# Placement of the expert-output combine steps (and the gathers tied to them) across the late attention steps of the static schedule

A Trainium2 kernel in raw Bass, reviewed for correctness before it was run.

## The reference

~~~python
import numpy as np
import jax
import jax.numpy as jnp
def _softmax(x, axis=-1):
    return jax.nn.softmax(x, axis=axis)
def _gelu(x):
    return jax.nn.gelu(x, approximate=True)
def _silu(x):
    return jax.nn.silu(x)
def _sigmoid(x):
    return jax.nn.sigmoid(x)
def _layernorm(x, axis=-1, eps=1e-05):
    m = jnp.mean(x, axis=axis, keepdims=True)
    v = jnp.var(x, axis=axis, keepdims=True)
    return (x - m) / jnp.sqrt(v + eps)
def _scatter_add(tgt, idx, src, axis=0):
    return tgt.at[idx].add(src)
def _segment_sum(src, seg, n):
    return jax.ops.segment_sum(src, seg, n)
kernel_name = 'mk_prb_d1_jaxref_r8_28bbe6'
def setup_inputs(seed: int=0):
    np.random.seed(seed)
    _w = jnp.asarray
    def _L0_attn_setup():
        import jax, jax.numpy as jnp
        import numpy as np
        D_MODEL = 256
        NUM_HEADS = 16
        THETA = 10000.0
        def _rope(t, cos, sin):
            x_even = t[..., 0::2]
            x_odd = t[..., 1::2]
            rot = jnp.stack((-x_odd, x_even), axis=-1).reshape(t.shape)
            return t * cos + rot * sin
        key = jax.random.key(seed)
        ks = jax.random.split(key, 5)
        bs, S, d = (4, 256, D_MODEL)
        std = (2.0 / (d + d)) ** 0.5
        x = jax.random.normal(ks[0], (bs, S, d), dtype=jnp.float32)
        wq = jax.random.normal(ks[1], (d, d), dtype=jnp.float32) * std
        wk = jax.random.normal(ks[2], (d, d), dtype=jnp.float32) * std
        wv = jax.random.normal(ks[3], (d, d), dtype=jnp.float32) * std
        wo = jax.random.normal(ks[4], (d, d), dtype=jnp.float32) * std
        return {'x': x, 'wq': wq, 'wk': wk, 'wv': wv, 'wo': wo}
    _L0_attn_in = _L0_attn_setup()
    def _L0_ffn_setup():
        import jax, jax.numpy as jnp
        import numpy as np
        E, K, H, I = (64, 6, 256, 176)
        NS = 2
        IS = NS * I
        CAP = 32
        T_TOKENS = (1, 128)
        SCALE = 0.02
        def _moe_infer(x, gate_w, w_gate, w_up, w_down):
            T = x.shape[0]
            TK = T * K
            logits = x @ gate_w.T
            scores = jax.nn.softmax(logits, axis=-1)
            topk_w, topk_i = jax.lax.top_k(scores, K)
            flat_i = topk_i.reshape(-1)
            flat_w = topk_w.reshape(-1)
            token_ids = jnp.arange(TK, dtype=jnp.int32) // K
            order = jnp.argsort(flat_i)
            sorted_e = flat_i[order]
            counts = jnp.bincount(flat_i, length=E)
            starts = jnp.concatenate([jnp.zeros((1,), counts.dtype), jnp.cumsum(counts)[:-1]])
            pos_sorted = jnp.arange(TK) - starts[sorted_e]
            pos = jnp.zeros((TK,), jnp.int32).at[order].set(pos_sorted.astype(jnp.int32))
            valid = pos < CAP
            slot = jnp.where(valid, pos, CAP)
            buf = jnp.zeros((E, CAP + 1, H), x.dtype).at[flat_i, slot].set(x[token_ids])
            g = jnp.einsum('ech,ehi->eci', buf, w_gate)
            u = jnp.einsum('ech,ehi->eci', buf, w_up)
            y = jnp.einsum('eci,eih->ech', jax.nn.silu(g) * u, w_down)
            out_slots = y[flat_i, slot] * (flat_w * valid)[:, None]
            return out_slots.reshape(T, K, H).sum(axis=1)
        key = jax.random.key(seed)
        ks = jax.random.split(key, 8)
        f32 = jnp.float32
        return {'hidden_states': jax.random.normal(ks[0], (*T_TOKENS, H), f32), 'gate_w': jax.random.normal(ks[1], (E, H), f32) * SCALE, 'w_gate': jax.random.normal(ks[2], (E, H, I), f32) * SCALE, 'w_up': jax.random.normal(ks[3], (E, H, I), f32) * SCALE, 'w_down': jax.random.normal(ks[4], (E, I, H), f32) * SCALE, 'sw_gate': jax.random.normal(ks[5], (H, IS), f32) * SCALE, 'sw_up': jax.random.normal(ks[6], (H, IS), f32) * SCALE, 'sw_down': jax.random.normal(ks[7], (IS, H), f32) * SCALE}
    _L0_ffn_in = _L0_ffn_setup()
    _d = {'L0_attn_x': _L0_attn_in['x'], 'L0_attn_wq': _L0_attn_in['wq'], 'L0_attn_wk': _L0_attn_in['wk'], 'L0_attn_wv': _L0_attn_in['wv'], 'L0_attn_wo': _L0_attn_in['wo'], 'L0_ffn_gate_w': _L0_ffn_in['gate_w'], 'L0_ffn_w_gate': _L0_ffn_in['w_gate'], 'L0_ffn_w_up': _L0_ffn_in['w_up'], 'L0_ffn_w_down': _L0_ffn_in['w_down'], 'L0_ffn_sw_gate': _L0_ffn_in['sw_gate'], 'L0_ffn_sw_up': _L0_ffn_in['sw_up'], 'L0_ffn_sw_down': _L0_ffn_in['sw_down']}
    _x0 = _d['L0_attn_x']
    _d['L0_attn_x'] = jax.random.normal(jax.random.fold_in(jax.random.key(seed), 1), (4, 512, 256), dtype=_x0.dtype)
    del _x0
    return _d
def reference(L0_attn_x, L0_attn_wq, L0_attn_wk, L0_attn_wv, L0_attn_wo, L0_ffn_gate_w, L0_ffn_w_gate, L0_ffn_w_up, L0_ffn_w_down, L0_ffn_sw_gate, L0_ffn_sw_up, L0_ffn_sw_down):
    def _L0_attn_ref(x, wq, wk, wv, wo):
        import jax, jax.numpy as jnp
        import numpy as np
        D_MODEL = 256
        NUM_HEADS = 16
        THETA = 10000.0
        def _rope(t, cos, sin):
            x_even = t[..., 0::2]
            x_odd = t[..., 1::2]
            rot = jnp.stack((-x_odd, x_even), axis=-1).reshape(t.shape)
            return t * cos + rot * sin
        bs, S, d = x.shape
        H = NUM_HEADS
        dk = d // H
        q = (x @ wq.T).reshape(bs, S, H, dk).transpose(0, 2, 1, 3)
        k = (x @ wk.T).reshape(bs, S, H, dk).transpose(0, 2, 1, 3)
        v = (x @ wv.T).reshape(bs, S, H, dk).transpose(0, 2, 1, 3)
        half = dk // 2
        inv_freq = THETA ** (-2.0 * jnp.arange(half, dtype=jnp.float32) / dk)
        pos = jnp.arange(S, dtype=jnp.float32)
        ang = pos[:, None] * inv_freq[None, :]
        cos = jnp.repeat(jnp.cos(ang), 2, axis=-1)
        sin = jnp.repeat(jnp.sin(ang), 2, axis=-1)
        q = _rope(q, cos, sin)
        k = _rope(k, cos, sin)
        scale = 1.0 / jnp.sqrt(jnp.asarray(dk, dtype=x.dtype))
        attn = jnp.einsum('bhqd,bhkd->bhqk', q, k) * scale
        causal = jnp.tril(jnp.ones((S, S), dtype=bool))
        attn = jnp.where(causal, attn, -jnp.inf)
        probs = jax.nn.softmax(attn, axis=-1)
        out = jnp.einsum('bhqk,bhkd->bhqd', probs, v)
        out = out.transpose(0, 2, 1, 3).reshape(bs, S, d)
        return out @ wo.T
    def _L0_ffn_ref(hidden_states, gate_w, w_gate, w_up, w_down, sw_gate, sw_up, sw_down):
        import jax, jax.numpy as jnp
        import numpy as np
        E, K, H, I = (64, 6, 256, 176)
        NS = 2
        IS = NS * I
        CAP = 32
        T_TOKENS = (1, 128)
        SCALE = 0.02
        def _moe_infer(x, gate_w, w_gate, w_up, w_down):
            T = x.shape[0]
            TK = T * K
            logits = x @ gate_w.T
            scores = jax.nn.softmax(logits, axis=-1)
            topk_w, topk_i = jax.lax.top_k(scores, K)
            flat_i = topk_i.reshape(-1)
            flat_w = topk_w.reshape(-1)
            token_ids = jnp.arange(TK, dtype=jnp.int32) // K
            order = jnp.argsort(flat_i)
            sorted_e = flat_i[order]
            counts = jnp.bincount(flat_i, length=E)
            starts = jnp.concatenate([jnp.zeros((1,), counts.dtype), jnp.cumsum(counts)[:-1]])
            pos_sorted = jnp.arange(TK) - starts[sorted_e]
            pos = jnp.zeros((TK,), jnp.int32).at[order].set(pos_sorted.astype(jnp.int32))
            valid = pos < CAP
            slot = jnp.where(valid, pos, CAP)
            buf = jnp.zeros((E, CAP + 1, H), x.dtype).at[flat_i, slot].set(x[token_ids])
            g = jnp.einsum('ech,ehi->eci', buf, w_gate)
            u = jnp.einsum('ech,ehi->eci', buf, w_up)
            y = jnp.einsum('eci,eih->ech', jax.nn.silu(g) * u, w_down)
            out_slots = y[flat_i, slot] * (flat_w * valid)[:, None]
            return out_slots.reshape(T, K, H).sum(axis=1)
        orig_shape = hidden_states.shape
        x = hidden_states.reshape(-1, orig_shape[-1])
        y = _moe_infer(x, gate_w, w_gate, w_up, w_down).reshape(orig_shape)
        shared = jax.nn.silu(hidden_states @ sw_gate) * (hidden_states @ sw_up) @ sw_down
        return y + shared
    x = L0_attn_x
    xn = _layernorm(x, axis=-1)
    x = x + _L0_attn_ref(xn, L0_attn_wq, L0_attn_wk, L0_attn_wv, L0_attn_wo) + _L0_ffn_ref(xn, L0_ffn_gate_w, L0_ffn_w_gate, L0_ffn_w_up, L0_ffn_w_down, L0_ffn_sw_gate, L0_ffn_sw_up, L0_ffn_sw_down)
    return x
_drawn_inputs = setup_inputs
def setup_inputs(seed=0):
    import zlib
    import numpy as np
    out = dict(_drawn_inputs(seed))
    spreads = {}
    factors = {'L0_ffn_gate_w': 8.0,
     'L0_ffn_w_gate': 8.0,
     'L0_ffn_w_up': 8.0,
     'L0_ffn_w_down': 8.0,
     'L0_ffn_sw_gate': 2.924,
     'L0_ffn_sw_up': 2.894,
     'L0_ffn_sw_down': 2.888}
    for name, (base, spread) in spreads.items():
        noise = np.random.default_rng([zlib.crc32(name.encode()), seed]).standard_normal(out[name].shape)
        drawn = base * np.exp(spread * noise) if base else spread * noise
        out[name] = jnp.asarray(drawn.astype(out[name].dtype))
    for name, factor in factors.items():
        out[name] = (out[name] * factor).astype(out[name].dtype)
    return out
~~~

## The kernel before

This version passed the check below.

Parts that the change does not touch are left out, as marked.

~~~python
from contextlib import ExitStack
import concourse.bass as bass
from concourse import mybir
ALU = mybir.AluOpType
ACT = mybir.ActivationFunctionType
AX = mybir.AxisListType
F32 = mybir.dt.float32
BF16 = mybir.dt.bfloat16
U32 = mybir.dt.uint32
P = 128
B, S, D = 4, 512, 256
T = B * S
NC = T // P
CB = S // P
H, DK = 16, 16
HB = P // DK
E, TOPK, CAP, I = 64, 6, 32, 176
IH = I // 2
IS = 2 * I
EG = P // CAP
NG = E // EG
NU = B * 2
NA = 2 * NU
NT = 6
KQ = NT * DK
KM = KQ + 3
EPS = 1e-5
BIG = 3.0e38
SM = [(0, 128), (128, 128), (256, 96)]
NDV = 2 + 3 * EG
C_ID, C_COS, C_SIN, C_BASE, C_OWN, C_PERM, C_TRI, C_M1, C_M2, C_IDS, C_END = (
    0, 128, 640, 1152, 1216, 1220, 1348, 1476, 1604, 1732, 1764)
def score_fills():
    first = [(qc, h, n) for qc, n in ((0, 4), (1, 2), (2, 1), (3, 1)) for h in range(0, 4, n)]
    second = [(kc, h, n) for kc, n in ((0, 1), (1, 1), (2, 2), (3, 4)) for h in range(0, 4, n)]
    return first, second
FIRST, SECOND = score_fills()
NF = len(FIRST)
PT_OFF = [0, 4 * 512, 4 * (512 + 384), 4 * (512 + 384 + 256)]
PT_W = 4 * (512 + 384 + 256 + 128)
MAX_Q = ((0, 1, 2), (3, 4, 5), (6, 7, 8), (9, 10))
EXP_Q = ((), (0, 1, 2), (3, 4, 5, 6), (7, 8, 9, 10))
def schedule():
    out = [("ln", 0)] + [("wT", i) for i in range(5)] + [("xT", c) for c in range(CB)] + [("ln", 1), ("proj", 0)]
    for c in range(CB, NC):
        out += [("xT", c), ("lg", c - CB)]
    out += [("lg", NC - CB + i) for i in range(CB)]
    out += [("route", 0), ("qk", 0), ("V", 0), ("weights", 0), ("sh", (0, 0)), ("pos", 0), ("pos", 1)]
    out += [("att", (0, 0)), ("att", (0, 1)), ("hot", 0), ("att", (0, 2)), ("att", (0, 3)), ("oh", 0),
            ("proj", 1), ("hot", 1), ("mT", 0), ("sh", (0, 1)),
            ("att", (1, 0)), ("att", (1, 1)), ("oh", 1), ("hot", 2), ("att", (1, 2)), ("att", (1, 3)), ("oh", 2), ("hot", 3),
            ("mT", 1), ("qk", 1), ("sh", (0, 2)), ("oh", 3), ("disp", 0), ("slots", 0), ("wperm", 0)]
    SUMS = [(12, 2), (12, 3)] + [(13, q) for q in range(4)] + [(14, 1), (14, 2), (14, 3)] + [(s, q) for s in (15, 16) for q in range(4)][:7]
    PROJ_STEPS = (2, 4, 6, 7, 8, 9)
    for s in range(2, NA + 3):
        experts = []
        for g in (2 * (s - 3), 2 * (s - 3) + 1) if s >= 3 else ():
            experts.append([("xg", g), ("gu", g), ("aT", g), ("dn", g)] if g < NG else [])
        experts = experts or [[], []]
        fill = []
        if s in PROJ_STEPS:
            fill.append(("proj", 2 + PROJ_STEPS.index(s)))
        if s % 4 == 1 and s < NA:
            fill.append(("V", s // 4))
        if 6 < s < NA - 1 and s % 4 != 2:
            fill.append(("sh", ((s - 3) // 4, (s - 3) % 4)))
        if s in (NA - 1, NA):
            fill += [("sh", (B - 1, m)) for m in ((0, 1) if s == NA - 1 else (2,))]
        if 6 <= s < NA + 2 and s % 4 == 2:
            fill += [("fin", s - 6 + i) for i in range(CB)]
        if s < NA + 2:
            for q in range(4):
                out.append(("att", (s, q)))
                if s >= 4 and s % 2 == 0:
                    out.append(("norm", ((s - 4) // 2, q)))
                if s == NA + 1:
                    out += [("norm", (NU - 1, q)), ("fsh", NC - CB + q), ("fin", NC - CB + q)]
                if (s, q) in SUMS:
                    c = SUMS.index((s, q))
                    out += [("comb", c)] + [("gather", c + CB)] * (c + CB < NC)
                if s == 3 and q == 1:
                    out.append(("qk", 2))
                out += experts[0][q:q + 1]
                if q >= 3:
                    out += experts[1][:1]
                    experts[1] = experts[1][1:]
        unit = (s - 3) // 2 if s >= 3 and s % 2 == 1 else NU
        if unit < NU - 1:
            out.append(("take", unit))
        if s < NA:
            out += fill[:1] + [("mT", s)]
            fill = fill[1:]
        while experts[1] or fill:
            out += experts[1][:1] + fill[:1]
            experts[1], fill = experts[1][1:], fill[1:]
        if s % 2 == 0 and 4 <= s and s // 2 + 1 < NU:
            out.append(("qk", s // 2 + 1))
        if s == 11:
            out += [("gather", i) for i in range(CB)]
        if s in (13, 14, 16):
            out += [("store", CB * {13: 0, 14: 1, 16: 2}[s] + i) for i in range(CB)]
    out += [("store", c) for c in range(12, NC)]
    return out
SCHED = schedule()
RING = {"wT": (1, "act"), "xT": (1, "act"), "lg": (1, "act"), "pos": (1, "dve"), "wperm": (1, "act"),
        "proj": (2, "dve"), "V": (2, "act"), "mT": (1, "act"), "xg": (1, "act"), "gu": (1, "dve"),
        "aT": (1, "act"), "dn": (1, "act"), "sh": (2, "dve"), "fsh": (1, "dve"), "fin": (1, "dve")}
EARLY_BANKS = 5
def ring_counts():
    fill, emptied, banks, before, count, last = {}, [], [], [], {"act": 0, "dve": 0}, {}
    early = True
    for stage in SCHED:
        early = early and stage[0] != "att"
        if stage[0] in RING:
            fill[stage] = len(emptied)
            k, engine = RING[stage[0]]
            for _ in range(k):
                n = len(emptied)
                count[engine] += 1
                emptied.append((engine, count[engine]))
                banks.append(n % (EARLY_BANKS if early else 2))
                before.append(last.get(banks[n]))
                last[banks[n]] = n
    return fill, emptied, banks, before
FILL, EMPTIED, BANKS, BEFORE = ring_counts()
LAST_EARLY = FILL[("pos", 1)]
def program(nc, x, wq, wk, wv, wo, gate_w, w_gate, w_up, w_down, sw_gate, sw_up, sw_down, const, out):
    xn_rows = nc.dram_tensor("xn_rows", (T, D), F32, kind="Internal").ap()
    y_rows = nc.dram_tensor("y_rows", (1 + E * CAP, D), F32, kind="Internal").ap()
    parts_d = nc.dram_tensor("parts_d", (2, 2, 3, DK, HB, S), BF16, kind="Internal").ap()
    with ExitStack() as ctx:
        def sb(name, shape, dt=F32):
            return ctx.enter_context(nc.sbuf_tensor(name, shape, dt))
        def bank(name):
            return ctx.enter_context(nc.psum_tensor(name, [P, 512], F32))
        def sem(name):
            return ctx.enter_context(nc.semaphore(name))
        cst = sb("cst", [P, C_END])
        cstb = sb("cstb", [P, C_END - C_TRI], BF16)
        identb = sb("identb", [P, P], BF16)
        onesb = sb("onesb", [P, P], BF16)
        onehat = sb("onehat", [P, 2, 32])
        graw = sb("graw", [E, D])
        wT = sb("wT", [P, 4, 2, D])
        gT = sb("gT", [P, 2, E])
        swg = sb("swg", [P, 2, IS])
        swu = sb("swu", [P, 2, IS])
        swd = sb("swd", [P, 3, D])
        acc = sb("acc", [P, NC, D])
        xnT = sb("xnT", [P, 2, T])
        st6 = sb("st6", [P, B, CB, 6])
        mv = sb("mv", [P, B, CB, 2])
        vareps = sb("vareps", [P, B, CB])
        std = sb("std", [P, B, CB])
        rstd = sb("rstd", [P, B, CB])
        newton = sb("newton", [P, B, CB])
        def carver(region):
            at = [0]
            def carve(n, dt=F32):
                lo = at[0]
                at[0] += n if dt == F32 else n // 2
                return region[:, lo:at[0]] if dt == F32 else region[:, lo:at[0]].bitcast(dt)
            return carve
        probs = sb("probs", [P, PT_W])
        att_mem = sb("att_mem", [P, CB * H * 32 + 2 * S + 3 * S])
        carve = carver(att_mem)
        vhat = carve(CB * H * 32).rearrange("p (c h w) -> p c h w", c=CB, h=H)
        aT = carve(2 * S).rearrange("p (k t) -> p k t", k=2)
        hT = carve(3 * S).rearrange("p (m t) -> p m t", m=3)
        carve = carver(att_mem)
        xn = carve(NC * D).rearrange("p (c d) -> p c d", c=NC)
        wgu_mem = sb("wgu_mem", [P, 2 * 2 * EG * 2 * I])
        carve = carver(wgu_mem)
        L = carve(NC * (E + 2)).rearrange("p (c e) -> p c e", c=NC)
        key = L[:, :, 0:E]
        Lrep = carve(NC * (E + 2)).rearrange("p (c e) -> p c e", c=NC)
        valid = Lrep[:, :, 0:E]
        mask = carve(NC * E, BF16).rearrange("p (c e) -> p c e", c=NC)
        cum = carve(NC * E, BF16).rearrange("p (c e) -> p c e", c=NC)
        ex = carve(NC * E).rearrange("p (c e) -> p c e", c=NC)
        pos1 = carve(NC * E, BF16).rearrange("p (c e) -> p c e", c=NC)
        carve = carver(wgu_mem)
        wraw = carve(8 * D).rearrange("p (w o d) -> p w o d", w=4, o=2)
        top8 = sb("top8", [P, NC, 8])
        negtop = sb("negtop", [P, NC])
        exsum = sb("exsum", [P, NC])
        rsum = sb("rsum", [P, NC])
        slot8 = sb("slot8", [P, NC, 8])
        slotu = sb("slotu", [P, NC, 8], U32)
        got = sb("got", [P, NG, NDV])
        tokf = sb("tokf", [P, NG])
        toku = sb("toku", [P, NG], U32)
        w3 = sb("w3", [P, NG, EG])
        wgot = sb("wgot", [P, NG])
        wslot = sb("wslot", [P, NG])
        exp_mem = sb("exp_mem", [P, 4 * D + 4 * P + 2 * D])
        carve = carver(exp_mem)
        xg = carve(4 * D).rearrange("p (a d) -> p a d", a=4)
        xgT = carve(4 * P).rearrange("p (a k t) -> p a k t", a=2, k=2)
        ys = carve(2 * D).rearrange("p (a d) -> p a d", a=2)
        carve = carver(exp_mem)
        disp = carve(NC * NG * NDV, BF16).rearrange("p (c g n) -> p c g n", c=NC, g=NG)
        wgu = wgu_mem[:, :].rearrange("p (a g e k i) -> p a g e k i", a=2, g=2, e=EG, k=2)
        wdn = sb("wdn", [P, 2, EG, 2, D])
        onehot = wdn[:, :, :, :, :].rearrange("p a e k d -> p (a e k d)").bitcast(BF16).rearrange(
            "p (n k e) -> p n k e", k=CAP, e=EG)
        th = sb("th", [P, I])
        ga = sb("ga", [P, I])
        hx = sb("hx", [P, I])
        hxT = sb("hxT", [IH, 2, P])
        zrow = sb("zrow", [1, D])
        tsh = sb("tsh", [P, S])
        gsh = sb("gsh", [P, S])
        rots = sb("rots", [P, 2, 2, S])
        rot1, rot2 = rots[:, 0, :, :], rots[:, 1, :, :]
        parts = sb("parts", [P, 2, 3, S], BF16)
        q6 = sb("q6", [P, 2, HB, S], BF16)
        k6 = sb("k6", [P, 2, HB, S], BF16)
        mx = sb("mx", [P, CB, 4])
        mres = sb("mres", [P, CB, 4])
        mp = sb("mp", [P, 2, CB, 3, 4], BF16)
        mrow = sb("mrow", [12, 2, S], BF16)
        denom = sb("denom", [P, S])
        wdn_flat = wdn[:, :, :, :, :].rearrange("p a e k d -> p (a e k d)")
        NGB = 4
        gb = [m[:, i * TOPK * D:(i + 1) * TOPK * D].rearrange("p (k d) -> p k d", k=TOPK)
              for m in (wdn_flat, wgu_mem) for i in range(NGB // 2)]
        ysum = wdn_flat[:, 2 * TOPK * D:(2 * TOPK + 1) * D]
        pmax = [bank(f"pmax{i}") for i in range(2)]
        psc = [bank(f"psc{i}") for i in range(2)]
        pO = bank("pO")
        pD = bank("pD")
        ring = [bank(f"ring{i}") for i in range(2)] + psc + [pO]
        id_in = sem("id_in"); c_in = sem("c_in"); w_in = sem("w_in"); sw_in = sem("sw_in")
        x_in = [sem(f"x_in{b}") for b in range(B)]
        xn_out = sem("xn_out")
        const_b = sem("const_b"); rsum_ready = sem("rsum_ready"); pool_set = sem("pool_set");
        var_ready = sem("var_ready"); std_ready = sem("std_ready")
        xn_ready = sem("xn_ready")
        ring_full = sem("ring_full"); act_emptied = sem("act_emptied"); dve_emptied = sem("dve_emptied")
        mask_ready = sem("mask_ready"); negtop_ready = sem("negtop_ready"); ex_ready = sem("ex_ready")
        cum_ready = sem("cum_ready"); onehot_ready = sem("onehot_ready"); onehot_used = sem("onehot_used"); taken = sem("taken")
        pos1_ready = sem("pos1_ready")
        weights_ready = sem("weights_ready"); got_ready = sem("got_ready")
        slots_ready = sem("slots_ready"); tok_ready = sem("tok_ready")
        xg_in = [sem(f"xg_in{i}") for i in range(4)]
        wgu_in = [sem(f"wgu_in{i}") for i in range(2)]
        wdn_in = [sem(f"wdn_in{i}") for i in range(2)]
        tanh_ready = sem("tanh_ready"); hx_ready = sem("hx_ready")
        y_out = [sem(f"y_out{i}") for i in range(2)]
        z_out = sem("z_out")
        tsh_ready = sem("tsh_ready")
        rot_ready = sem("rot_ready"); parts_ready = sem("parts_ready")
# ... lines 254 to 954 left out
_INS = ["L0_attn_x", "L0_attn_wq", "L0_attn_wk", "L0_attn_wv", "L0_attn_wo", "L0_ffn_gate_w", "L0_ffn_w_gate",
        "L0_ffn_w_up", "L0_ffn_w_down", "L0_ffn_sw_gate", "L0_ffn_sw_up", "L0_ffn_sw_down"]
def kernel(**inputs):
# ... lines 958 to 962 left out
    for name in _INS + ["const"]:
        a = constants(_np) if name == "const" else _np.ascontiguousarray(inputs[name])
        arrays[f"in_{name}"] = a
        args.append(nc.dram_tensor(f"in_{name}", a.shape, F32, kind="ExternalInput").ap())
    out = nc.dram_tensor("out0", (B, S, D), F32, kind="ExternalOutput").ap()
# ... lines 968 to 971 left out
~~~

## The change

The change redistributes the 16 combine steps, each of which sums a token chunk's gathered expert rows, over attention steps 11 to 16. The first combine moves up into step 11, the step-12 ones move so that three are done by the end of that step, step 14 keeps a single one, and steps 15 and 16 use all four quarter slots. Each of the first 12 combines still brings along the refill of its gather buffer four chunks ahead, and the batched output stores keep their places. The aim is to even out vector work beside attention.

~~~diff
--- before.py
+++ after.py
@@ -49,9 +49,9 @@
     out += [("att", (0, 0)), ("att", (0, 1)), ("hot", 0), ("att", (0, 2)), ("att", (0, 3)), ("oh", 0),
             ("proj", 1), ("hot", 1), ("mT", 0), ("sh", (0, 1)),
             ("att", (1, 0)), ("att", (1, 1)), ("oh", 1), ("hot", 2), ("att", (1, 2)), ("att", (1, 3)), ("oh", 2), ("hot", 3),
             ("mT", 1), ("qk", 1), ("sh", (0, 2)), ("oh", 3), ("disp", 0), ("slots", 0), ("wperm", 0)]
-    SUMS = [(12, 2), (12, 3)] + [(13, q) for q in range(4)] + [(14, 1), (14, 2), (14, 3)] + [(s, q) for s in (15, 16) for q in range(4)][:7]
+    SUMS = [(11, 3), (12, 1), (12, 3)] + [(13, q) for q in range(4)] + [(14, 3)] + [(s, q) for s in (15, 16) for q in range(4)]
     PROJ_STEPS = (2, 4, 6, 7, 8, 9)
     for s in range(2, NA + 3):
         experts = []
         for g in (2 * (s - 3), 2 * (s - 3) + 1) if s >= 3 else ():
~~~

## The check

The check is the build for the chip, then a run in the instruction-level simulator with its race detector on. The run must end, and the outputs must be finite and agree with the reference within bounds. The ways it can end:

A. it passes
B. a data race: two accesses to the same memory (SBUF, PSUM or DRAM) that nothing orders, a PSUM bank conflict among them
C. a semaphore race: a wait that different increments can meet, or an increment or clear that is not ordered with a wait and can change what the wait sees
D. deadlock or hang: instructions wait on each other for ever, whether the build finds the cycle, the simulator stops, or the run times out
E. NaN or inf turns up in an output or on the way
F. wrong values: finite, but they differ from the reference by more than the check allows
G. a read of memory that was never written or still holds another tile's data, or an access out of bounds
H. the build refuses the kernel: no space, an operand or instruction that the hardware rules do not allow, or a check of the builder such as low-precision accumulation
I. the chip stops the program with an error

## The review, before the run

Only the list `SUMS` changes, so the question is whether the new order in `SCHED` still respects the dependencies between `gather`, `comb`, `fin` and `store`. The engine bodies are not shown. The stage loop and the buffer declarations are enough to trace the order.

**Count.** The new list holds 3 + 4 + 1 + 8 = 16 entries, equal to `NC`. Every `comb` 0..15 is emitted once. `[("gather", c + CB)] * (c + CB < NC)` emits gathers 4..15 once, and the `s == 11` line emits gathers 0..3. There are no duplicates or gaps.

**Stores.** These are safe.
- The stores after s=13 need chunks 0..3, and combs 0..6 are out by then.
- The stores after s=14 need chunks 4..7, and comb 7 sits at (14, 3).
- The stores after s=16 need chunks 8..11, and all combs are out by then.
- The last four stores come at the end.

**PSUM ring.** `comb` and `gather` are not keys of `RING`, so `FILL`, `EMPTIED`, `BANKS` and `BEFORE` do not move.

**Expert memory reuse.** The `gb` buffers alias `wdn_flat` and `wgu_mem`. The last experts are g = 14 and 15, emitted at s=10, and at s=11 the expert lists are empty. Gathering within s=11 is therefore plausible with respect to weights and `y_rows`. The column ranges fit: two buffers take 3072 columns of 4096 in `wdn_flat`, with `ysum` after them, and 3072 of 5632 in `wgu_mem`.

**Gather before combine.** This place deserves the least trust. The first four gathers are emitted by `if s == 11: out += [("gather", i) for i in range(CB)]`. That line stands at the bottom of the step body, after the loop over `q`. The combine for `(s, q) in SUMS` is emitted inside that loop. Before the change the first entry was (12, 2), so gathers 0..3 came first. Now the first entry is (11, 3), and the emitted order is:

1. `("att", (11, 3))`
2. `("comb", 0)`
3. `("gather", 4)`
4. `("take", 4)`, `("sh", (2, 0))`, `("mT", 11)`
5. `("gather", 0)`, 1, 2, 3

So comb 0 stands before the gather that fills its input. Gather 4 also stands before gather 0.

There are `NGB = 4` buffers, so chunks 0 and 4 share one. Gather 4 overwrites what comb 0 reads, so it has to wait for one finished combine. Comb 0 has to wait for gather 0's DMA completion, 16 on that buffer's semaphore.

If the issuing engine walks `SCHED` in order, it blocks at gather 4 until comb 0 finishes. The combining engine blocks at comb 0 until gather 0 lands. Gather 0 is queued behind gather 4 on the blocked engine, so this is a closed cycle. If one engine did both jobs, comb 0 would still wait for a later instruction of its own queue. Attention on the other engines then starves as well.

**Ways it could come out differently.**
- If gather 4 did not wait for a combine, it would land in buffer 0 first and satisfy comb 0's wait with chunk 4's rows, giving wrong values or a race. The earlier passing kernel reused four buffers for 16 chunks under a race detector, so that wait must exist.
- If the gathers were issued in a separate loop over c instead of from `SCHED`, the order would not matter. The stages are put in `SCHED` as interleaved refills, which argues against this.

Later entries are in order: comb 1 at (12, 1) follows gathers 0..3. Shapes, dtypes and arithmetic are untouched, so numerics and build rules look safe.

Chances: A 4, B 2, C 1, D 88, E 0.5, F 2, G 1.5, H 1, I 0.

Forecast: D.

## The result

The version deadlocked.

~~~text
DeadlockException: Deadlock detected!
simulate(): machine quiescent with 8 timeline(s) still parked — deadlock:
  core 0 I-1703: parked on SemWait { wait: SyncWait { sync_type: semaphore, id: 115, ant_name: Some("ring_full"), wait_mode: sem_ge_imm, wait_value: Some(160), wait_reg: None }, receive_overhead_ns: 8 }
  core 0 I-1705: parked on DeviceAcquire { device: Engine { engine: Activation, component: WAIT_STAGE }, role: OTHER, parts: DeviceParts { mask: 65535, mode: 0 } }
  core 0 I-3012: parked on SemWait { wait: SyncWait { sync_type: semaphore, id: 158, ant_name: Some("gb_in0"), wait_mode: sem_ge_imm, wait_value: Some(96), wait_reg: None }, receive_overhead_ns: 7 }
  core 0 I-3014: parked on DeviceAcquire { device: Engine { engine: DVE, component: WAIT_STAGE }, role: OTHER, parts: DeviceParts { mask: 65535, mode: 0 } }
  core 0 I-3016: parked on DeviceAcquire { device: Engine { engine: DVE, component: WAIT_STAGE }, role: OTHER, parts: DeviceParts { mask: 65535, mode: 0 } }
  core 0 I-329: parked on SemWait { wait: SyncWait { sync_type: semaphore, id: 154, ant_name: Some("sc_full"), wait_mode: sem_ge_imm, wait_value: Some(132), wait_reg: None }, receive_overhead_ns: 0 }
  core 0 I-6012: parked on SemWait { wait: SyncWait { sync_type: semaphore, id: 117, ant_name: Some("dve_emptied"), wait_mode: sem_ge_imm, wait_value: Some(55), wait_reg: None }, receive_overhead_ns: 12 }
  core 0 I-622: parked on SemWait { wait: SyncWait { sync_type: semaphore, id: 162, ant_name: Some("gb_used"), wait_mode: sem_ge_imm, wait_value: Some(1), wait_reg: None }, receive_overhead_ns: 8 }
  Core 0: DVE waits for PL, PL waits for DVE.
  Core 0: DVE is stuck at I-3012 (TensorReduce, kernel.py:721): gb_in0 (Sem158) is 0 and must be >= 96. PL I-623 (DMACopy, kernel.py:438) would add 16, but comes 1 instruction after I-622, where PL is stuck; 23 more instructions would add to it.
  Core 0: PL is stuck at I-622 (RegisterMove, just before kernel.py:438): gb_used (Sem162) is 0 and must be >= 1. DVE I-3012 (TensorReduce, kernel.py:721) would add 1, but DVE is stuck at it; 15 more instructions would add to it.
  Core 0: PE is stuck at I-6012 (EventSemaphore, just before kernel.py:886): dve_emptied (Sem117) is 54 and must be >= 55. DVE I-3019 (TensorScalarPtr, kernel.py:694) would add 1, but comes 4 instructions after I-3012, where DVE is stuck; 23 more instructions would add to it.
[cut]
~~~

## The repair

A later version passed the same check. Against the failing version:

~~~diff
--- before.py
+++ after.py
@@ -44,19 +44,19 @@
     out = [("ln", 0)] + [("wT", i) for i in range(5)] + [("xT", c) for c in range(CB)] + [("ln", 1), ("proj", 0)]
     for c in range(CB, NC):
         out += [("xT", c), ("lg", c - CB)]
     out += [("lg", NC - CB + i) for i in range(CB)]
     out += [("route", 0), ("qk", 0), ("V", 0), ("weights", 0), ("sh", (0, 0)), ("pos", 0), ("pos", 1)]
     out += [("att", (0, 0)), ("att", (0, 1)), ("hot", 0), ("att", (0, 2)), ("att", (0, 3)), ("oh", 0),
             ("proj", 1), ("hot", 1), ("mT", 0), ("sh", (0, 1)),
             ("att", (1, 0)), ("att", (1, 1)), ("oh", 1), ("hot", 2), ("att", (1, 2)), ("att", (1, 3)), ("oh", 2), ("hot", 3),
             ("mT", 1), ("qk", 1), ("sh", (0, 2)), ("oh", 3), ("disp", 0), ("slots", 0), ("wperm", 0)]
-    SUMS = [(11, 3), (12, 1), (12, 3)] + [(13, q) for q in range(4)] + [(14, 3)] + [(s, q) for s in (15, 16) for q in range(4)]
+    SUMS = [(12, 3)] + [(13, q) for q in range(4)] + [(14, 1), (14, 2), (14, 3)] + [(s, q) for s in (15, 16) for q in range(4)]
     PROJ_STEPS = (2, 4, 6, 7, 8, 9)
     for s in range(2, NA + 3):
         experts = []
         for g in (2 * (s - 3), 2 * (s - 3) + 1) if s >= 3 else ():
             experts.append([("xg", g), ("gu", g), ("aT", g), ("dn", g)] if g < NG else [])
         experts = experts or [[], []]
         fill = []
         if s in PROJ_STEPS:
             fill.append(("proj", 2 + PROJ_STEPS.index(s)))
~~~

## Why

The fault is the first entry of the new `SUMS`, `(11, 3)`, set against `if s == 11: out += [("gather", i) for i in range(CB)]`. That second line stands at the bottom of the body for `s`, after the whole loop over `q`. The line that emits the combines stands inside that loop: `out += [("comb", c)] + [("gather", c + CB)] * (c + CB < NC)`.

For s = 11 the stages come out in this order:

1. `("att", (11, 3))`
2. `("comb", 0)`
3. `("gather", 4)`
4. `("take", 4)`, `("sh", (2, 0))`, `("mT", 11)`
5. `("gather", 0)` to `("gather", 3)`

Before the change the first entry was `(12, 2)`, so gathers 0 to 3 preceded every combine.

The tool's numbers fit this order. There are `NGB = 4` buffers, so chunks 0, 4, 8 and 12 share buffer 0. DVE is stuck at I-3012, a TensorReduce that needs `gb_in0` at 96, which is six increments of 16, one per `TOPK` row. The semaphore is 0. PL I-623 and 23 more instructions would add to it, 24 in all, or four gathers of six copies. So no gather into buffer 0 has been issued yet.

PL is stuck at I-622, one instruction before the first of those 24, and needs `gb_used` at 1. I-3012 and 15 more instructions would add to `gb_used`, 16 in all, one per combine. I-3012 is therefore the first combine. A wait for one finished combine fits the refill of buffer 0 by gather 4.

In code order on PL, the waiting refill comes first and gather 0 stands behind it. On DVE, comb 0 is at the head of the queue. DVE waits for a gather that PL has not reached, and PL waits for the combine that DVE cannot start.

PE is a follower. Its `dve_emptied` increment comes from I-3019, 4 instructions after I-3012. Nothing in the printed part of the message ties the parked waits on `ring_full` and `sc_full` into the cycle.

The repair changes only `SUMS`. What removes the fault is that its first entry is now `(12, 3)`. Comb 0 and gather 4 then come after the end of step 11, where gathers 0 to 3 are emitted. Each later gather is emitted only after the combine that frees its buffer, and each later combine after its own gather. This removes the cycle and does not merely silence the check.

The loss of `(12, 1)` and the return of `(14, 1)` and `(14, 2)` have nothing to do with the deadlock. They keep the count at 1 + 4 + 3 + 8 = 16. They also keep combs 0 to 3 before the stores of step 13 and combs 4 to 7 before those of step 14.

A smaller repair would keep the failing list and replace `(11, 3)` by `(12, 0)` (not run). Moving the four gathers ahead of the `q` loop of step 11 would also put them first (not run). Whether `y_rows` and the aliased buffers are ready that early is not settled.

Lines 438 and 721 are not printed. Naming I-622 as gather 4 and I-3012 as comb 0 rests on the semaphore names, the counts and the schedule.

## On a chip

It would hang on a chip too: PL and DVE each wait on a semaphore that the other would raise, by an instruction it has not yet run. This rests on the waits in the tool message and on the Trainium skill's page "Debugging Trainium Hangs", which lists an unsatisfiable set of semaphore waits as a cause of kernel hangs; it was not run on a chip.

## The review in hindsight

The review named the cause and the letter. The deciding step was to write out the stages of step 11 in emission order: "So comb 0 stands before the gather that fills its input. Gather 4 also stands before gather 0." That came from seeing that the `s == 11` line stands after the loop over `q`, while `SUMS` is read inside it.

The second good step was to infer the refill's wait from the passing version, where four buffers served 16 chunks under the race detector. The tool confirmed it as `gb_used` at 1.

One number was wrong. The review had comb 0 wait for "16 on that buffer's semaphore", but the run shows 96. The printed `gb` view with `k=TOPK` hinted at six rows per gather, though the copies themselves are in the lines left out. The cycle does not depend on that value. The closing check, "comb 1 at (12, 1) follows gathers 0..3", was also right, and it points to the first entry as the one at fault.

## What to carry to other kernels

When a change moves consumers in a static schedule, write out the flattened stage order around the first consumer and check that the prologue which fills its buffers comes earlier. A statement at the bottom of a loop body runs after everything emitted by the inner loop, even when both carry the same step number. With refills that wait for a buffer to be released, a refill queued ahead of the first fill of the same buffer on the same engine closes a cycle, so check the first trip separately from the steady state.
